# A change to a kernel

A Trainium2 kernel in raw Bass. Each change is traced through the code before it is run; then its result is given, and at the end why.

## The inputs

From the reference program:

~~~python
kernel_name = 'mk_prb_d1_jaxref_r8_58ccf2'
_drawn_inputs = setup_inputs
def setup_inputs(seed: int=0):
    np.random.seed(seed)
    _w = jnp.asarray
    def _L0_attn_setup():
        import jax, jax.numpy as jnp
        import numpy as np
        B, S, D = (2, 256, 256)
        N_HEADS, N_KV_HEADS = (16, 4)
        HEAD_DIM = D // N_HEADS
        def _apply_rope(xh, positions):
            Dh = xh.shape[-1]
            half = Dh // 2
            freqs = 1.0 / 10000.0 ** (jnp.arange(half, dtype=jnp.float32) / half)
            angles = positions[:, None].astype(jnp.float32) * freqs[None, :]
            cos, sin = (jnp.cos(angles), jnp.sin(angles))
            xp = xh.reshape(*xh.shape[:-1], half, 2)
            x0, x1 = (xp[..., 0], xp[..., 1])
            r0 = x0 * cos - x1 * sin
            r1 = x0 * sin + x1 * cos
            return jnp.stack([r0, r1], axis=-1).reshape(xh.shape)
        key = jax.random.key(seed)
        ks = jax.random.split(key, 5)
        x = jax.random.normal(ks[0], (B, S, D), dtype=jnp.float32)
        W_q = jax.random.normal(ks[1], (D, D), dtype=jnp.float32) * 0.02
        W_k = jax.random.normal(ks[2], (D, N_KV_HEADS * HEAD_DIM), dtype=jnp.float32) * 0.02
        W_v = jax.random.normal(ks[3], (D, N_KV_HEADS * HEAD_DIM), dtype=jnp.float32) * 0.02
        W_o = jax.random.normal(ks[4], (D, D), dtype=jnp.float32) * 0.02
        return {'x': x, 'W_q': W_q, 'W_k': W_k, 'W_v': W_v, 'W_o': W_o}
    _L0_attn_in = _L0_attn_setup()
    def _L0_ffn_setup():
        import jax, jax.numpy as jnp
        import numpy as np
        NUM_EXPERTS = 8
        TOP_K = 2
        HIDDEN = 256
        INTER = 256
        SWIGLU_LIMIT = 7.0
        BATCH, SEQ = (4, 256)
        key = jax.random.key(seed)
        k0, k1, k2, k3, k4 = jax.random.split(key, 5)
        x = jax.random.normal(k0, (BATCH, SEQ, HIDDEN), jnp.float32)
        Wr = jax.random.normal(k1, (HIDDEN, NUM_EXPERTS), jnp.float32) * 0.02
        Wg = jax.random.normal(k2, (NUM_EXPERTS, HIDDEN, INTER), jnp.float32) * 0.02
        Wu = jax.random.normal(k3, (NUM_EXPERTS, HIDDEN, INTER), jnp.float32) * 0.02
        Wd = jax.random.normal(k4, (NUM_EXPERTS, INTER, HIDDEN), jnp.float32) * 0.02
        return {'hidden_states': x, 'Wr': Wr, 'Wg': Wg, 'Wu': Wu, 'Wd': Wd}
    _L0_ffn_in = _L0_ffn_setup()
    _d = {'L0_attn_x': _L0_attn_in['x'], 'L0_attn_W_q': _L0_attn_in['W_q'], 'L0_attn_W_k': _L0_attn_in['W_k'], 'L0_attn_W_v': _L0_attn_in['W_v'], 'L0_attn_W_o': _L0_attn_in['W_o'], 'L0_ffn_Wr': _L0_ffn_in['Wr'], 'L0_ffn_Wg': _L0_ffn_in['Wg'], 'L0_ffn_Wu': _L0_ffn_in['Wu'], 'L0_ffn_Wd': _L0_ffn_in['Wd']}
    _x0 = _d['L0_attn_x']
    _d['L0_attn_x'] = jax.random.normal(jax.random.fold_in(jax.random.key(seed), 1), (2, 1024, 256), dtype=_x0.dtype)
    del _x0
    return _d
def setup_inputs(seed=0):
    import zlib
    import numpy as np
    out = dict(_drawn_inputs(seed))
    spreads = {}
    factors = {'L0_attn_W_q': 8.0,
     'L0_attn_W_k': 8.0,
     'L0_attn_W_v': 8.0,
     'L0_attn_W_o': 8.0,
     'L0_ffn_Wr': 5.458,
     'L0_ffn_Wg': 4.736,
     'L0_ffn_Wu': 4.683,
     'L0_ffn_Wd': 4.686}
    for name, (base, spread) in spreads.items():
        noise = np.random.default_rng([zlib.crc32(name.encode()), seed]).standard_normal(out[name].shape)
        drawn = base * np.exp(spread * noise) if base else spread * noise
        out[name] = jnp.asarray(drawn.astype(out[name].dtype))
    for name, factor in factors.items():
        out[name] = (out[name] * factor).astype(out[name].dtype)
    return out
~~~

## The kernel

This version passes the check below. Parts that the changes do not touch are left out, as marked.

~~~python
import math
from contextlib import ExitStack
import numpy as np
import concourse.bass as bass
from concourse import mybir
F32 = mybir.dt.float32
F32R = mybir.dt.float32r
BF16 = mybir.dt.bfloat16
I32 = mybir.dt.int32
U32 = mybir.dt.uint32
ALU = mybir.AluOpType
ACT = mybir.ActivationFunctionType
X_AXIS = mybir.AxisListType.X
P = 128
HD = 16
LN_EPS = 1e-5
CLAMP = 7.0
FAR = 3.0e38
def build(nc, x, w_q, w_k, w_v, w_o, w_r, w_g, w_u, w_d, cos_t, sin_t, out):
    B, S, D = x.shape
    C = D // P
    NH = w_q.shape[1] // HD
    KV = w_k.shape[1] // HD
    R = NH // KV
    E, _, F = w_g.shape
    NT = B * S // P
    ST_T = S // P
    G = B * KV
    HALF = S // 2
    KT = S // P
    QT = HALF // P
    TB = 4
    STACK = 4 * HD
    QUART = HALF // 2
    NB = 4
    KCOLS = HALF + QUART
    SLOTS = 2 * NT + E - 1
    STEPS = R // 2 * QT
    NI = 4 * STEPS
    NTAKEN = 3 * STEPS
    NV = KV * HD + E
    SW = SLOTS + SLOTS % 2
# ... lines 43 to 46 left out
    q_hl = nc.dram_tensor("q_hl", [B, NH, 2 * HD, S], F32, kind="Internal").ap()
    k_hl = nc.dram_tensor("k_hl", [B, 2, 2, KV * HD, 2 * HALF], F32, kind="Internal").ap()
    xn_d = nc.dram_tensor("xn_d", [NT * P, D], F32, kind="Internal").ap()
    rows_out = nc.dram_tensor("rows_out", [SLOTS * P, D], F32, kind="Internal").ap()
    with ExitStack() as ctx:
        def sb(name, shape, dt=F32):
            return ctx.enter_context(nc.sbuf_tensor(name, shape, dt))
        def sem(name):
            return ctx.enter_context(nc.semaphore(name))
# ... lines 56 to 58 left out
        KC = KV // 2
# ... lines 60 to 68 left out
        cos_s = sb("cos_s", [P, S])
# ... lines 70 to 90 left out
        def in_work(a, b):
            used[0] += a * b
            assert used[0] <= 2 * C * 2 * F
            return work[:, used[0] - a * b:used[0]].rearrange("p (a b) -> p a b", b=b)
# ... lines 95 to 127 left out
        def in_spare(n, width):
            return spare[:, n * width:(n + 1) * width]
        rows = [in_spare(i, D) for i in range(4)]
        rows_t = [in_spare(4 + i, D).rearrange("p (c n) -> p c n", c=C) for i in range(2)]
        act_g = [in_spare(6 + i, F) for i in range(2)]
        act_h = [in_spare(8 + i, F) for i in range(2)]
# ... lines 134 to 148 left out
        gain = [xn_t[0][:, i, :] for i in range(2)]
        larger = xn_t[1][:, 0, :]
# ... lines 151 to 156 left out
        bank = [ctx.enter_context(nc.psum_tensor(f"bank{i}", [P, 1024], F32)) for i in range(4)]
        def half_bank(i):
            return bank[i // 2][:, 512 * (i % 2):512 * (i % 2) + 512]
# ... lines 160 to 166 left out
        gu_ps = [half_bank(2), half_bank(3)]
        y_ps = [half_bank(7)[:, i * D:(i + 1) * D] for i in range(2)]
        idle_ps = half_bank(7)[:, 0:P]
        last_y_ps = gu_ps[SLOTS % 2][:, 0:D]
# ... lines 171 to 175 left out
        def side(o, s):
            return o.rearrange("p (n d) -> p n d", d=32)[:, :, HD * s:HD * (s + 1)]
# ... lines 178 to 191 left out
        vr_ready = sem("vr_ready")
        vr_taken = sem("vr_taken")
        pj_ready = sem("pj_ready")
        pj_copied = sem("pj_copied")
        swapped = sem("swapped")
        cos_done = sem("cos_done")
        sin_done = sem("sin_done")
        rope_done = sem("rope_done")
        hi_ready = sem("hi_ready")
        lo_ready = sem("lo_ready")
        qk_stored = [sem(f"qk_stored{m}") for m in range(NB)]
        route = sem("route")
        choices_ready = sem("choices_ready")
# ... lines 205 to 214 left out
        tokens_ready = sem("tokens_ready")
        rows_loaded = [sem(f"rows_loaded{i}") for i in range(4)]
        xt_ready = sem("xt_ready")
        rows_t_ready = sem("rows_t_ready")
        gu_ready = sem("gu_ready")
        silu_ready = sem("silu_ready")
        clip_done = sem("clip_done")
        act_ready = sem("act_ready")
        y_ready = sem("y_ready")
        y_copied = sem("y_copied")
        y_stored = [sem(f"y_stored{i}") for i in range(4)]
        q_loaded = [sem(f"q_loaded{i}") for i in range(4)]
        m_loaded = [sem(f"m_loaded{i}") for i in range(2)]
# ... lines 228 to 231 left out
        mx_scored = sem("mx_scored")
# ... lines 233 to 250 left out
        stored = [sem(f"stored{i}") for i in range(4)]
        BLOCKS = 2 * B
        PARTS = [(k, m) for b in range(B) for k, m in ((2 * b, 2), (2 * b + 1, 2), (2 * b, 0), (2 * b, 1), (2 * b + 1, 0), (2 * b + 1, 1))]
        NP = len(PARTS)
        VECTOR_COS = (3, 5, 7, 9, 11)
        AHEAD = 2
        PART_SLOTS = (1, 3, 5, 7, 9, 11, 14, 17, 20, 23, 26, 29)
        KEYS_LOAD, FIRST_LOAD, SECOND_LOAD = 11, 12, 16
        LATE_LOADS = {22: (0,), 25: (1,), 28: (2, 3), 30: (4, 5)}
        def part_rows(q):
            return P if PARTS[q][1] < 2 else KV * HD
        def vector_cos(q):
            return q in VECTOR_COS
        def projected(k, m):
            if m < 2:
                return xn_t[k][:, m, :]
            return rope_hi[k][:, :].bitcast(F32) if k < 2 else raw_k[k - 2]
        def stored_before(q):
            return sum(32 if PARTS[o][1] < 2 else 64 for o in range(q % NB, q, NB))
        def part_at(t):
            return PART_SLOTS.index(t) if t in PART_SLOTS else None
        FIRST_SHARED, SHARED = 16, 21
        def shared_with(t):
            n = t - FIRST_SHARED
            if not 0 <= n < SHARED:
                return []
            return list(range(2 * STEPS * n // SHARED, 2 * STEPS * (n + 1) // SHARED))
        def out_tiles(n):
            return (range(0, KT), range(KT, KT + QT), range(KT + QT, NT))[n]
        def max_bank(v, i):
            return first_mx_ps[i % 4] if v < 2 else mx_ps[(NI * v + i) % 3]
        def scored(v, i):
            return NI * v + i + 1
        def taken(v, n):
            return NTAKEN * v + n
        def key_block(kt):
            return kt // QT * QT + (3, 1, 2, 0)[kt % QT]
# ... lines 288 to 315 left out
            def load_q(g, h, i, heads=(0, 1)):
                b, kv = g // KV, g % KV
                src = q_hl[b].rearrange("(r k) d q -> k d r q", k=KV)[kv][:, :, h * HALF:(h + 1) * HALF]
                for s in heads:
                    for j in range(2):
                        rows_from = STACK * s + 2 * HD * j
                        sp.dma_start(qs[i][rows_from:rows_from + 2 * HD, :, :].bitcast(F32),
                                     src[:, s::2, :]).then_inc(q_loaded[i], 16)
            def twice(g, j, half, cols):
                kv = g % KV
                return k_hl[g // KV, half, j, HD * kv:HD * (kv + 1), cols].unsqueeze(1).to_broadcast(
                    [HD, 2, cols.stop - cols.start])
            def load_ka(g, p):
                for half in range(2):
                    for j in range(2):
                        low, high = 2 * HD * j, STACK + 2 * HD * j
                        sp.dma_start(ka[p][low:low + 2 * HD, half, :].bitcast(F32),
                                     twice(g, j, half, slice(QUART, KCOLS))).then_inc(ka_loaded[p], 16)
                        sp.dma_start(ka[p][high:high + 2 * HD, half, :].bitcast(F32),
                                     twice(g, j, half, slice(0, HALF))).then_inc(ka_loaded[p], 16)
            def load_kb(g, p):
                for half in range(2):
                    for j in range(4):
                        sp.dma_start(kb[p][2 * HD * j:2 * HD * (j + 1), half, :].bitcast(F32),
                                     twice(g, j % 2, half, slice(HALF - P, 2 * HALF - P))).then_inc(kb_loaded[p], 16)
            def load_m(i):
                for n in range(4):
                    to = ms[i][0:P:32, :, :].rearrange("s j (t c) -> s (j t) c", c=P)
                    sp.dma_start(to[:, :, 32 * n:32 * (n + 1)].bitcast(F32),
                                 m_turned[i][32 * n:32 * (n + 1), :]).then_inc(m_loaded[i], 16)
            def parts_stored(last):
                for q in range(max(0, last - NB + 1), last + 1):
                    sp.wait_ge(qk_stored[q % NB], stored_before(q + NB))
# ... lines 349 to 400 left out
        def _(pool):
# ... lines 402 to 436 left out
            for m in mx:
                pool.memset(m[:, 0:STEPS, 1:2], -FAR).then_inc(stacks_padded, 1)
            pool.sem_inc(o_t_free, 2)
            def gather_rows(t):
                pool.indirect_dma_start(
                    out=rows[t % 4], out_offset=None, in_=xn_d[:, :],
                    in_offset=bass.IndirectOffsetOnAxis(ap=token_of[:, t:t + 1], axis=0)).then_inc(rows_loaded[t % 4], 16)
            def times_cos(q):
                (k, m), n, rows_q = PARTS[q], q % NB, part_rows(q)
                if not vector_cos(q):
                    pool.wait_ge(pj_copied, 3 * k + m + 1)
                    if q >= NB:
                        pool.wait_ge(hi_ready, q - NB + 1)
                        pool.wait_ge(lo_ready, q - NB + 1)
                    pool.tensor_tensor(rope_a[n][0:rows_q, 0:HALF], projected(k, m)[0:rows_q, :],
                                       cos_s[0:rows_q, k % 2 * HALF:(k % 2 + 1) * HALF], ALU.mult).then_inc(cos_done, 1)
            def times_sin(q):
                (k, m), n, rows_q = PARTS[q], q % NB, part_rows(q)
                pool.wait_ge(swapped, q + 1)
                pool.tensor_tensor(rope_b[n][0:rows_q, :], rope_b[n][0:rows_q, :],
                                   sin_s[0:rows_q, k % 2 * HALF:(k % 2 + 1) * HALF], ALU.mult).then_inc(sin_done, 1)
            pool.wait_ge(small_loaded, 16 * 6)
            pool.wait_ge(xn_stored, 16 * 2 * B)
# ... lines 460 to 464 left out
            times_cos(1)
            times_sin(1)
            times_cos(2)
            for t in range(4, SLOTS):
                pool.wait_ge(xt_ready, t - 3)
                gather_rows(t)
                if part_at(t - 4) is not None and part_at(t - 4) + AHEAD < NP:
                    q = part_at(t - 4) + AHEAD
                    if q >= 3:
                        times_cos(q)
                    times_sin(q)
            def stage_v(g, p):
                pool.tensor_copy(v_st[p][:, :, 0:HD],
                                 v_all[:, (g // KV) * ST_T:(g // KV + 1) * ST_T, (g % KV) * HD:(g % KV + 1) * HD]).then_inc(v_staged, 1)
# ... lines 479 to 482 left out
            for i in range(4):
                pool.wait_ge(y_stored[i], 16 * len(range(i, SLOTS, 4)))
            def mix_tile(t):
                for k in range(2):
# ... lines 487 to 491 left out
                for k in range(2):
                    pool.tensor_scalar(y_got[k][:, :], y_got[k][:, :], gate[:, k, t:t + 1], None,
                                       ALU.mult).then_inc(mix, 1)
                pool.wait_ge(mix, 4 * t + 2)
                pool.tensor_tensor(y_got[0][:, :], y_got[0][:, :], y_got[1][:, :], ALU.add).then_inc(mix, 1)
# ... lines 497 to 499 left out
            MIX_UNITS = 12
            for u in range(2 * G - 1):
# ... lines 502 to 505 left out
                pool.tensor_tensor(side(o_n[h], g % 2), side(o_q, 0),
                                   rden[:, :].unsqueeze(2).to_broadcast([P, HALF // 32, HD]), ALU.mult).then_inc(divided, 1)
                if u < MIX_UNITS:
                    for t in range(u * NT // MIX_UNITS, (u + 1) * NT // MIX_UNITS):
# ... lines 510 to 518 left out
        def _(act):
            def by_chunk(w):
                return w.rearrange("(c p) n -> p c n", p=P)
# ... lines 522 to 524 left out
            act.dma_start(wqk[:, :, NH * HD:], by_chunk(w_k)).then_inc(small_loaded, 16)
            act.dma_start(cos_s[:, :], cos_t).then_inc(small_loaded, 16)
            act.dma_start(sin_s[:, :], sin_t).then_inc(small_loaded, 16)
            def copy_columns(k):
                for c in range(C):
                    act.wait_ge(tr_ready, C * k + c + 1)
                    act.activation(xn_t[k][:, c, :], tr_ps[c], ACT.Copy).then_inc(xn_t_ready, 1)
                act.wait_ge(xn_ready, 2 * (k + 1))
                act.dma_start(xn_d[k * TB * P:(k + 1) * TB * P, :].rearrange("(t p) d -> p t d", p=P),
                              xn[:, k * TB:(k + 1) * TB, :]).then_inc(xn_stored, 16)
# ... lines 535 to 548 left out
            def copy_projected(k):
                act.wait_ge(pj_ready, 3 * (k + 1))
                for m in range(3):
                    rows_m = (P, P, KV * HD)[m]
                    act.activation(projected(k, m)[0:rows_m, :], pj_ps[k][m][0:rows_m, :], ACT.Copy).then_inc(pj_copied, 1)
            expert_reg = act.alloc_register("act_expert")
            def take_weights(t):
                act.reg_load(expert_reg, slot_ei[0:1, bass.ds(t, 1)])
                e = act.snap(expert_reg, min_val=0, max_val=E - 1)
                act.activation(w_now[t % 2].rearrange("p c n -> p (c n)"),
                               wgu[:, e, :, :].rearrange("p c n -> p (c n)"), ACT.Copy).then_inc(weights_ready, 1)
            copy_projected(0)
            act.wait_ge(hot_tile_ready, 1)
            act.activation(in_tile[:, :, 1, :], hot_tile, ACT.Copy, scale=partition_no[:, 0:1]).then_inc(in_tile_ready, 1)
            copy_projected(1)
            act.wait_ge(experts_known, 1)
# ... lines 565 to 568 left out
            def high_part(q):
                n = q % NB
                act.wait_ge(rope_done, q + 1)
                if q >= NB:
                    act.wait_ge(qk_stored[n], stored_before(q))
                act.activation(rope_hi[n][:, :], rope_a[n][:, :], ACT.Copy).then_inc(hi_ready, 1)
            def take_gain(v, k):
                act.wait_ge(mx_scored, scored(v, 4 * k))
                act.activation(gain[k % 2], max_bank(v, 4 * k), ACT.Relu).then_inc(gain_ready, 1)
            def first_gains(steps):
                for n in steps:
                    take_gain(n // STEPS, n % STEPS)
            def expert(t, i, last=False, beside=()):
                act.wait_ge(gu_ready, t + 1)
                act.activation(act_g[i], gu_ps[i][:, 0:F], ACT.Silu).then_inc(silu_ready, 1)
                if not last:
                    act.wait_ge(xt_ready, t + 2)
                    act.activation(rows_t[1 - i].rearrange("p c n -> p (c n)"), xt_ps[1 - i],
                                   ACT.Copy).then_inc(rows_t_ready, 1)
                if t + 2 < SLOTS:
                    take_weights(t + 2)
                first_gains(beside)
            act.wait_ge(xt_ready, 1)
            act.activation(rows_t[0].rearrange("p c n -> p (c n)"), xt_ps[0],
                           ACT.Copy).then_inc(rows_t_ready, 1)
            def store_y(t, i):
                act.wait_ge(y_copied, t + 1)
                act.dma_start(rows_out[bass.ts(t, P), :], y_s[i]).then_inc(y_stored[i], 16)
# ... lines 597 to 607 left out
            def exps(u, first=False, ahead=True):
                for kt in range(KT):
                    s = KT * u + kt
                    if not first or kt >= 2:
                        act.wait_ge(products_done, s - 1)
                    for j in range(2):
                        act.wait_ge(st_ready, 2 * s + j + 1)
                        act.activation(probs[kt % 2][:, 2 * j:2 * j + 2, :].rearrange("p r q -> p (r q)"),
                                       st_ps[j][:, :], ACT.Exp, scale=1.0 / math.sqrt(HD)).then_inc(exp_done, 1)
                    if ahead:
                        take_gain(u + 2, kt)
# ... lines 619 to 622 left out
        def _(dve):
            dve.sem_inc(o_free, 1)
            for b in range(B):
                for h in range(2):
                    k = 2 * b + h
                    t0 = b * ST_T + h * TB
                    N_LN = 2
# ... lines 630 to 648 left out
                    nc.vector.scalar_tensor_tensor(neg_shift[h][:, :], mean_var[h][:, :, 0], -1.0, rstd[h][:, :],
                                                   ALU.mult, ALU.mult).then_inc(shift_ready, 1)
                    for j in range(TB // 2):
                        last = nc.vector.tensor_scalar(xn[:, t0 + j, :], xs[:, t0 + j, :], mean_var[h][:, j, 0:1],
# ... lines 653 to 663 left out
            def link(ins):
                ins.then_inc(route, 1)
                n_route[0] += 1
                dve.wait_ge(route, n_route[0])
# ... lines 668 to 670 left out
            def pick(lg, k):
                link(nc.vector.tensor_reduce(top[:, k, :], lg[:, :, :], X_AXIS, ALU.max))
                link(nc.vector.tensor_tensor(cand[:, :, :], lg[:, :, :],
                                             top[:, k, :].unsqueeze(2).to_broadcast([P, NT, E]), ALU.is_ge))
                link(nc.vector.scalar_tensor_tensor(cand[:, :, :], cand[:, :, :], -float(E), numbers,
                                                    ALU.mult, ALU.add))
                link(nc.vector.tensor_reduce(choice[:, k, :], cand[:, :, :], X_AXIS, ALU.min))
                link(nc.vector.tensor_tensor(onehot[:, k, :, :], cand[:, :, :],
                                             choice[:, k, :].unsqueeze(2).to_broadcast([P, NT, E]), ALU.is_equal))
# ... lines 680 to 708 left out
            def in_pairs(a):
                return a.rearrange("p n (a b) -> p n a b", b=2)
            def of_number(pairs, width):
                return pairs.unsqueeze(2).to_broadcast([P, pairs.shape[1], width // 2, 2])
            def of_column(row, count):
                return row.rearrange("p (a b) -> p a b", b=2).unsqueeze(1).to_broadcast([P, count, row.shape[1] // 2, 2])
# ... lines 715 to 717 left out
            nc.vector.tensor_tensor(in_pairs(in_tile[:, :, 0, :]), in_pairs(hot_tile), of_number(tile_first[:, :, :], SW),
                                    ALU.mult).then_inc(in_tile_ready, 1)
            for i in range(4):
                n = slice(8 * i, 8 * (i + 1))
                nc.vector.tensor_tensor(in_pairs(in_row[:, n, :]), of_number(place_row[:, n, :], P), of_column(row_no[:, :], 8),
                                        ALU.is_equal).then_inc(in_row_ready, 1)
            def rope_sum(q):
                if 1 <= q <= NP:
                    n, rows_q = (q - 1) % NB, part_rows(q - 1)
                    dve.wait_ge(cos_done, q)
                    dve.wait_ge(sin_done, q)
                    added = nc.vector.tensor_tensor(rope_a[n][0:rows_q, 0:HALF], rope_a[n][0:rows_q, 0:HALF],
                                                    rope_b[n][0:rows_q, :], ALU.add)
                    if PARTS[q - 1][1] < 2:
                        added.then_inc(rope_done, 1)
                    else:
                        added.then_inc(k_summed, 1)
                        dve.wait_ge(k_summed, sum(PARTS[o][1] == 2 for o in range(q)))
                        nc.vector.tensor_tensor(rope_a[n][rows_q:P, 0:QUART], rope_a[n][0:rows_q, 0:QUART],
                                                rope_a[n][0:rows_q, QUART:HALF], ALU.subtract)
                        nc.vector.tensor_tensor(rope_a[n][rows_q:P, QUART:HALF], rope_a[n][0:rows_q, QUART:HALF],
                                                rope_a[n][0:rows_q, P:P + QUART], ALU.subtract).then_inc(rope_done, 1)
            def rope_step(q):
                if 2 <= q <= NP + 1:
                    n = (q - 2) % NB
                    dve.wait_ge(hi_ready, q - 1)
                    dve.wait_ge(rope_done, q - 1)
                    if q >= NB + 2:
                        dve.wait_ge(qk_stored[n], stored_before(q - 2))
                    nc.vector.tensor_tensor(rope_lo[n], rope_a[n][:, :],
                                            rope_hi[n][:, :].bitcast(F32), ALU.subtract).then_inc(lo_ready, 1)
                if q < NP:
                    (k, m), n, rows_q = PARTS[q], q % NB, part_rows(q)
                    dve.wait_ge(pj_copied, 3 * k + m + 1)
                    if q >= NB:
                        dve.wait_ge(rope_done, q - NB + 1)
                    nc.vector.stream_shuffle(rope_b[n][0:rows_q, :], projected(k, m)[0:rows_q, :],
                                             [d ^ 1 for d in range(32)]).then_inc(swapped, 1)
                    if vector_cos(q):
                        if q >= NB:
                            dve.wait_ge(hi_ready, q - NB + 1)
                            dve.wait_ge(lo_ready, q - NB + 1)
                        nc.vector.tensor_tensor(rope_a[n][0:rows_q, 0:HALF], projected(k, m)[0:rows_q, :],
                                                cos_s[0:rows_q, k % 2 * HALF:(k % 2 + 1) * HALF], ALU.mult).then_inc(cos_done, 1)
            dve.wait_ge(inverse_ready, 1)
            link(nc.vector.tensor_copy(token_part[:, :], inverse_ps[:, 0:SLOTS]))
            nc.vector.tensor_tensor(token_of[:, :], inverse_ps[:, SW:SW + SLOTS], token_part[:, :], ALU.add).then_inc(tokens_ready, 1)
            link(nc.vector.tensor_tensor(slot_ge[:, :, :], ends[:, :].unsqueeze(1).to_broadcast([P, SLOTS, E]),
                                         slot_no[:, :, :], ALU.is_le))
            link(nc.vector.reduce_sum(slot_e[:, :], slot_ge[:, :, :], axis=X_AXIS))
            nc.vector.tensor_scalar(slot_ei[:, :], slot_e[:, :], float(E - 1), None, ALU.min).then_inc(experts_known, 1)
            rope_step(0)
            dve.wait_ge(gate_exp, 1)
            link(nc.vector.tensor_scalar(gate_t[:, 2, :], gate_t[:, 1, :], 1.0, None, ALU.add))
            link(nc.vector.reciprocal(gate[:, 0, :], gate_t[:, 2, :]))
            nc.vector.tensor_tensor(gate[:, 1, :], gate_t[:, 1, :], gate[:, 0, :], ALU.mult).then_inc(gates_ready, 1)
            def take_a(v, h, k):
                i = 4 * k + 1
                dve.wait_ge(mx_scored, scored(v, i))
                nc.vector.reduce_max(mx[h][:, STEPS + k, 0:1], max_bank(v, i), axis=X_AXIS).then_inc(mx_taken, 1)
            def take_b(v, h, k):
                i = 4 * k + 2
                dve.wait_ge(mx_scored, scored(v, i))
                nc.vector.reduce_max(mx[h][:, STEPS + k, 1:2], max_bank(v, i), axis=X_AXIS).then_inc(mx_taken, 1)
                dve.wait_ge(mx_scored, scored(v, i + 1))
                dve.wait_ge(gain_ready, STEPS * v + k + 1)
                nc.vector.tensor_tensor_reduce(larger, max_bank(v, i + 1), gain[k % 2], scale=1.0, scalar=-FAR,
                                               op0=ALU.add, op1=ALU.max,
                                               accum_out=mx[h][:, k, 0:1]).then_inc(mx_taken, 1)
            def join_maxima(v, h):
                dve.wait_ge(mx_taken, taken(v + 1, 0))
                nc.vector.tensor_reduce(neg_mx[:, :], mx[h][:, :, :], X_AXIS, ALU.max, negate=True).then_inc(neg_mx_ready, 1)
            def split_maxima(v, h):
                neg = neg_mx[:, :].rearrange("p (s n) -> p s n", s=2)
                halves = m_split[:, :].rearrange("p (s l n) -> p s l n", s=2, l=2)
                dve.wait_ge(neg_mx_ready, v + 1)
                if v:
                    dve.wait_ge(m_turned_ready, v)
                nc.vector.tensor_copy(halves[:, :, 0, :], neg).then_inc(m_hi_ready, 1)
                dve.wait_ge(m_hi_ready, v + 1)
                nc.vector.tensor_tensor(halves[:, :, 1, :], neg, halves[:, :, 0, :].bitcast(F32),
                                        ALU.subtract).then_inc(m_split_ready, 1)
            def turn_maxima(v, h):
                dve.wait_ge(m_split_ready, v + 1)
                if v >= 2:
                    dve.wait_ge(m_loaded[h], 64 * (v // 2))
                nc.vector.transpose(m_turned[h][:, :], m_split[:, :].bitcast(F32)).then_inc(m_turned_ready, 1)
            def first_max(n):
                v, k = n // STEPS, n % STEPS
                take_a(v, v, k)
                take_b(v, v, k)
                if v and k == 0:
                    turn_maxima(0, 0)
                if k == STEPS - 1:
                    join_maxima(v, v)
                    split_maxima(v, v)
            def expert(t, i):
                dve.wait_ge(silu_ready, t + 1)
                nc.vector.tensor_scalar(act_g[i], act_g[i], CLAMP, -CLAMP, ALU.min, ALU.max).then_inc(clip_done, 1)
                dve.wait_ge(clip_done, t + 1)
                if t >= 2:
                    dve.wait_ge(y_ready, t - 1)
                nc.vector.tensor_tensor(act_h[i], gu_ps[i][:, F:2 * F], act_g[i], ALU.mult).then_inc(act_ready, 1)
            def take_y(t, q, i, stores, y=None):
                dve.wait_ge(y_ready, t + 1)
                if stores is not None:
                    dve.wait_ge(y_stored[q], stores)
                nc.vector.tensor_copy(y_s[q], y_ps[i] if y is None else y).then_inc(y_copied, 1)
            for t in range(SLOTS):
                if t >= 2:
                    take_y(t - 2, (t - 2) % 4, t % 2, 16 * ((t - 2) // 4) if t >= 6 else None)
                expert(t, t % 2)
                for n in shared_with(t):
                    first_max(n)
                if t == 0:
                    rope_sum(1)
                    rope_step(1)
                if part_at(t) is not None:
                    rope_sum(part_at(t) + AHEAD)
                    rope_step(part_at(t) + AHEAD)
            for t in range(SLOTS - 2, SLOTS):
                take_y(t, t % 4, t % 2, 16 * (t // 4), last_y_ps if t == SLOTS - 1 else None)
            def turn_output(u, first=False):
                dve.wait_ge(products_done, KT * (u + 1))
                if not first:
                    dve.wait_ge(divided, u)
                nc.vector.transpose(o_q, o_ps).then_inc(o_free, 1)
            def invert_sums(u):
                dve.wait_ge(o_free, u + 2)
                nc.vector.reciprocal(rden[:, :], o_q.rearrange("p (n d) -> p n d", d=32)[:, :, HD]).then_inc(rden_ready, 1)
            def turn_back(g, h):
                dve.wait_ge(divided, 2 * g + h + 1)
                dve.wait_ge(o_t_free, g + h)
                nc.vector.transpose(o_t[h], o_n[h]).then_inc(attn_ready, 1)
# ... lines 852 to 875 left out
            def finish(n):
                for t in out_tiles(n):
                    dve.wait_ge(wo_ready, t + 1)
                    if t >= 4:
                        dve.wait_ge(stored[t % 4], 16 * (t // 4))
                    nc.vector.tensor_tensor(fin[t % 4], wo_ps[t % 3][:, 0:D], xs[:, t, :], ALU.add).then_inc(fin_ready, 1)
# ... lines 882 to 891 left out
            nc.vector.tensor_tensor(side(o_n[1], 1), side(o_q, 0),
                                    rden[:, :].unsqueeze(2).to_broadcast([P, HALF // 32, HD]), ALU.mult).then_inc(divided, 1)
            dve.wait_ge(divided, u + 2)
            nc.vector.transpose(attn_t[:, KC - 1, (B - 1) * S + HALF:B * S], o_n[1]).then_inc(attn_ready, 1)
            finish(2)
        @block.tensor
        def _(pe):
# ... lines 899 to 902 left out
            def columns(k):
                pe.wait_ge(xn_ready, 2 * (k + 1))
                for c in range(C):
                    if k:
                        pe.wait_ge(xn_t_ready, C * (k - 1) + c + 1)
                    for j in range(TB):
                        last = nc.tensor.transpose(tr_ps[c][:, j * P:(j + 1) * P],
                                                   xn[:, k * TB + j, c * P:(c + 1) * P], ident[:, :])
                    last.then_inc(tr_ready, 1)
# ... lines 912 to 925 left out
            def queries_keys(k, parts=(0, 1, 2)):
                for m in parts:
                    rows_m = (P, P, KV * HD)[m]
                    if k >= 2:
                        pe.wait_ge(pj_copied, 3 * (k - 2) + m + 1)
                    for c in range(C):
                        last = mm(pj_ps[k][m][0:rows_m, :], wqk[:, c, m * P:m * P + rows_m], xn_t[k][:, c, :],
                                  start=(c == 0), stop=(c == C - 1))
                    last.then_inc(pj_ready, 1)
# ... lines 935 to 952 left out
            def score_first(v, q, p, k):
                i, j, rows = 4 * k, k // QT, slice(k % QT * P, (k % QT + 1) * P)
                if v or k:
                    pe.wait_ge(mx_taken, taken(v, 3 * k - 1))
                low, high = max_bank(v, i), max_bank(v, i + 1)
                mm(low.rearrange("p (c n) -> p c n", c=2), qs[q][0:STACK, j, rows], ka[p][0:STACK, :, QUART:HALF],
                   start=True, stop=True).then_inc(mx_scored, 1)
                mm(high.rearrange("p (c n) -> p c n", c=2), qs[q][STACK:P, j, rows], ka[p][STACK:P, :, 0:QUART],
                   start=True, stop=True).then_inc(mx_scored, 1)
            def score_high(v, q, p, k, waited=False):
                i, j, rows = 4 * k + 2, k // QT, slice(k % QT * P, (k % QT + 1) * P)
                if (v or k) and not waited:
                    pe.wait_ge(mx_taken, taken(v, 3 * k))
                mm(max_bank(v, i).rearrange("p (c n) -> p c n", c=2), qs[q][STACK:P, j, rows], ka[p][STACK:P, :, QUART:HALF],
                   start=True, stop=True).then_inc(mx_scored, 1)
            def score_low(v, q, p, k):
                i, j, rows = 4 * k + 3, k // QT, slice(k % QT * P, (k % QT + 1) * P)
                pe.wait_ge(gain_ready, STEPS * v + k + 1)
                mm(max_bank(v, i).rearrange("p (c n) -> p c n", c=2), qs[q][0:STACK, j, rows], ka[p][0:STACK, :, 0:QUART],
                   start=True, stop=True).then_inc(mx_scored, 1)
            def score_second(v, q, p, k, waited=False):
                if (v or k) and not waited:
                    pe.wait_ge(mx_taken, taken(v, 3 * k))
                pe.wait_ge(gain_ready, STEPS * v + k + 1)
                score_high(v, q, p, k, True)
                score_low(v, q, p, k)
            def first_step(n):
                v, k = n // STEPS, n % STEPS
                if k == 0:
                    pe.wait_ge(q_loaded[v], 64)
                pe.wait_ge(mx_taken, taken(v, 3 * k))
                i, j, rows = 4 * k, k // QT, slice(k % QT * P, (k % QT + 1) * P)
                for n, (half, keys) in enumerate(((slice(0, STACK), slice(QUART, HALF)), (slice(STACK, P), slice(0, QUART)),
                                                  (slice(STACK, P), slice(QUART, HALF)), (slice(0, STACK), slice(0, QUART)))):
                    mm(max_bank(v, i + n).rearrange("p (c n) -> p c n", c=2), qs[v][half, j, rows], ka[0][half, :, keys],
                       start=True, stop=True).then_inc(mx_scored, 1)
            expert_reg = [pe.alloc_register(f"expert{i}") for i in range(4)]
            def load_expert(t, i):
                pe.reg_load(expert_reg[i], slot_ei[0:1, bass.ds(t, 1)])
            def expert_of(i):
                return pe.snap(expert_reg[i], min_val=0, max_val=E - 1)
            def to_columns(t, i):
                for c in range(C):
                    last = nc.tensor.transpose(xt_ps[i % 2][:, c * P:(c + 1) * P], rows[i][:, c * P:(c + 1) * P], ident[:, :])
                last.then_inc(xt_ready, 1)
            def gate_up(t, i):
                pe.wait_ge(weights_ready, t + 1)
                pe.wait_ge(rows_t_ready, t + 1)
                for f in range(2 * F // P):
                    for c in range(C):
                        last = mm(gu_ps[i % 2][:, f * P:(f + 1) * P], w_now[i % 2][:, c, f * P:(f + 1) * P], rows_t[i % 2][:, c, :],
                                  start=(c == 0), stop=(c == C - 1))
                last.then_inc(gu_ready, 1)
            def down(t, i, y=None):
                e = expert_of(i)
                if t and y is None:
                    pe.wait_ge(y_copied, t)
                pe.wait_ge(act_ready, t + 1)
                for c in range(C):
                    last = mm(y_ps[i % 2] if y is None else y, act_h[i % 2][:, c * P:(c + 1) * P], wdn[:, e, c, :],
                              start=(c == 0), stop=(c == C - 1))
                last.then_inc(y_ready, 1)
            def expert(t, i, loads, beside=()):
                last = t == SLOTS - 1
                gate_up(t, i)
                if not last:
                    load_expert(t + 1, (i + 1) % 4)
                    pe.wait_ge(rows_loaded[(i + 1) % 4], loads)
                    to_columns(t + 1, (i + 1) % 4)
                if t < 2:
                    queries_keys(2 * B - 1, [t + 1])
                for n in beside:
                    first_step(n)
                if t:
                    down(t - 1, (i - 1) % 4)
            pe.wait_ge(experts_known, 1)
# ... lines 1029 to 1039 left out
            down(SLOTS - 1, (SLOTS - 1) % 4, last_y_ps)
            def scores(q, v, p, kt, s, j, banks=None, parts=(0, 1)):
                if s is not None and parts[0] == 0:
                    pe.wait_ge(exp_done, 2 * (s - 1) + j + 1)
# ... lines 1044 to 1056 left out
            def values(p, kt, s, u, columns=slice(0, HALF)):
                if columns.start == 0:
                    pe.wait_ge(exp_done, 2 * (s + 1))
                    if kt == 0:
                        pe.wait_ge(o_free, u + 1)
                for r in range(R):
                    last = mm(o_ps[32 * r:32 * (r + 1), columns], v_st[p][:, key_block(kt), :], probs[kt % 2][:, r, columns],
                              start=(kt == 0 and columns.start == 0), stop=(kt == KT - 1), skip_group_check=True)
                if columns.stop == HALF:
                    last.then_inc(products_done, 1)
            def values_between(q, kv, p, kt, s, u, score):
                scores(q, kv, p, kt + 1, s + 1, 1, None, (0,))
                score_high(*score)
                if kt == 0 and u % 2 == 0:
                    pe.wait_ge(v_staged, u // 2 + 1)
                values(p, kt, s, u, slice(0, P))
                score_low(*score)
                scores(q, kv, p, kt + 1, s + 1, 1, None, (1,))
                values(p, kt, s, u, slice(P, HALF))
# ... lines 1076 to 1078 left out
            scores(0, 0, 0, 0, None, 0)
            pe.wait_ge(y_copied, SLOTS)
            scores(0, 0, 0, 0, None, 1)
            def project_tile(t, chunks):
# ... lines 1083 to 1098 left out
            def project(n, kt):
                jobs = [(t, c) for t in out_tiles(n) for c in range(KC)]
                for t, c in jobs[len(jobs) * kt // KT:len(jobs) * (kt + 1) // KT]:
                    project_tile(t, [c])
# ... lines 1103 to 1145 left out
def rope_tables(seq):
    half = HD // 2
    freqs = (np.float32(1.0) / np.power(np.float32(10000.0), np.arange(half, dtype=np.float32) / np.float32(half))).astype(np.float32)
    angles = np.arange(seq, dtype=np.float32)[:, None] * freqs[None, :]
    dims = np.arange(P) % HD
    sign = np.where(dims % 2 == 0, -1.0, 1.0).astype(np.float32)
    cos_t = np.cos(angles)[:, dims // 2].T
    sin_t = np.sin(angles)[:, dims // 2].T * sign[:, None]
    return np.ascontiguousarray(cos_t, np.float32), np.ascontiguousarray(sin_t, np.float32)
NAMES = ["L0_attn_x", "L0_attn_W_q", "L0_attn_W_k", "L0_attn_W_v", "L0_attn_W_o",
         "L0_ffn_Wr", "L0_ffn_Wg", "L0_ffn_Wu", "L0_ffn_Wd"]
def kernel(**inputs):
    import concourse.bacc as bacc
    from concourse.bass_utils import run_bass_kernel_spmd
    nc = bacc.Bacc("TRN2", target_bir_lowering=False, num_devices=1)
    arrays = {f"in_{n}": np.ascontiguousarray(inputs[n]) for n in NAMES}
    seq = arrays["in_L0_attn_x"].shape[1]
    arrays["rope_cos"], arrays["rope_sin"] = rope_tables(seq)
    args = [nc.dram_tensor(n, a.shape, F32, kind="ExternalInput").ap() for n, a in arrays.items()]
    out = nc.dram_tensor("out", arrays["in_L0_attn_x"].shape, F32, kind="ExternalOutput").ap()
    build(nc, *args, out)
    r = run_bass_kernel_spmd(nc, [arrays], core_ids=[0])
    return r.results[0]["out"]
~~~

## The check

Each version is built for the chip and then run in the instruction-level simulator with its race detector on. The run must end, and the outputs must be finite and agree with the reference within bounds. A version can fail by a data race, a semaphore race, a deadlock, NaN or inf, wrong values, a read of memory that it has not written, or a refusal by the build. The simulator fills memory that was never written with NaN and refuses most reads of bytes that still belong to an earlier tile. The race detector takes semaphore waits and drains, with what follows from them, as order. Queue order serves between TensorE's matmuls and transposes, except in the row-tile case below; on another engine it does not order a compute instruction's write after an earlier compute instruction's read, whatever the distance. It also counts as data races, when nothing orders them, two engines on one PSUM bank and 32-partition quadrant, reads included; two matmuls from different row tiles of one tiling mode into one bank and quadrant; and two Pool instructions in which different Q7 cores both read or both write the same 16 partitions, the cores being counted from each operand's start partition. A wait on an engine's compute instruction covers its earlier compute instructions. Most reads of SBUF or PSUM bytes last written under another tensor's name are refused, padding included.

## Change 1, to the kernel above

~~~diff
--- before.py
+++ after.py
@@ -195,6 +195,7 @@
         pj_copied = sem("pj_copied")
         swapped = sem("swapped")
         cos_done = sem("cos_done")
+        vector_cos_done = sem("vector_cos_done")
         sin_done = sem("sin_done")
         rope_done = sem("rope_done")
         hi_ready = sem("hi_ready")
@@ -218,7 +219,6 @@
         rows_t_ready = sem("rows_t_ready")
         gu_ready = sem("gu_ready")
         silu_ready = sem("silu_ready")
-        clip_done = sem("clip_done")
         act_ready = sem("act_ready")
         y_ready = sem("y_ready")
         y_copied = sem("y_copied")
@@ -254,7 +254,7 @@
         NP = len(PARTS)
         VECTOR_COS = (3, 5, 7, 9, 11)
         AHEAD = 2
-        PART_SLOTS = (1, 3, 5, 7, 9, 11, 14, 17, 20, 23, 26, 29)
+        PART_SLOTS = (1, 3, 5, 7, 9, 11, 13, 15, 19, 24, 29, 34)
         KEYS_LOAD, FIRST_LOAD, SECOND_LOAD = 11, 12, 16
         LATE_LOADS = {22: (0,), 25: (1,), 28: (2, 3), 30: (4, 5)}
         def part_rows(q):
@@ -468,8 +468,8 @@
             for t in range(4, SLOTS):
                 pool.wait_ge(xt_ready, t - 3)
                 gather_rows(t)
-                if part_at(t - 4) is not None and part_at(t - 4) + AHEAD < NP:
-                    q = part_at(t - 4) + AHEAD
+                if part_at(t - 5) is not None and part_at(t - 5) + AHEAD < NP:
+                    q = part_at(t - 5) + AHEAD
                     if q >= 3:
                         times_cos(q)
                     times_sin(q)
@@ -579,12 +579,12 @@
                 for n in steps:
                     take_gain(n // STEPS, n % STEPS)
             def expert(t, i, last=False, beside=()):
-                act.wait_ge(gu_ready, t + 1)
-                act.activation(act_g[i], gu_ps[i][:, 0:F], ACT.Silu).then_inc(silu_ready, 1)
                 if not last:
                     act.wait_ge(xt_ready, t + 2)
                     act.activation(rows_t[1 - i].rearrange("p c n -> p (c n)"), xt_ps[1 - i],
                                    ACT.Copy).then_inc(rows_t_ready, 1)
+                act.wait_ge(gu_ready, t + 1)
+                act.activation(act_g[i], gu_ps[i][:, 0:F], ACT.Silu).then_inc(silu_ready, 1)
                 if t + 2 < SLOTS:
                     take_weights(t + 2)
                 first_gains(beside)
@@ -724,7 +724,11 @@
             def rope_sum(q):
                 if 1 <= q <= NP:
                     n, rows_q = (q - 1) % NB, part_rows(q - 1)
-                    dve.wait_ge(cos_done, q)
+                    by_vector = sum(vector_cos(o) for o in range(q))
+                    if vector_cos(q - 1):
+                        dve.wait_ge(vector_cos_done, by_vector)
+                    else:
+                        dve.wait_ge(cos_done, q - by_vector)
                     dve.wait_ge(sin_done, q)
                     added = nc.vector.tensor_tensor(rope_a[n][0:rows_q, 0:HALF], rope_a[n][0:rows_q, 0:HALF],
                                                     rope_b[n][0:rows_q, :], ALU.add)
@@ -737,7 +741,7 @@
                                                 rope_a[n][0:rows_q, QUART:HALF], ALU.subtract)
                         nc.vector.tensor_tensor(rope_a[n][rows_q:P, QUART:HALF], rope_a[n][0:rows_q, QUART:HALF],
                                                 rope_a[n][0:rows_q, P:P + QUART], ALU.subtract).then_inc(rope_done, 1)
-            def rope_step(q):
+            def rope_low_part(q):
                 if 2 <= q <= NP + 1:
                     n = (q - 2) % NB
                     dve.wait_ge(hi_ready, q - 1)
@@ -746,6 +750,7 @@
                         dve.wait_ge(qk_stored[n], stored_before(q - 2))
                     nc.vector.tensor_tensor(rope_lo[n], rope_a[n][:, :],
                                             rope_hi[n][:, :].bitcast(F32), ALU.subtract).then_inc(lo_ready, 1)
+            def rope_swap(q):
                 if q < NP:
                     (k, m), n, rows_q = PARTS[q], q % NB, part_rows(q)
                     dve.wait_ge(pj_copied, 3 * k + m + 1)
@@ -758,7 +763,7 @@
                             dve.wait_ge(hi_ready, q - NB + 1)
                             dve.wait_ge(lo_ready, q - NB + 1)
                         nc.vector.tensor_tensor(rope_a[n][0:rows_q, 0:HALF], projected(k, m)[0:rows_q, :],
-                                                cos_s[0:rows_q, k % 2 * HALF:(k % 2 + 1) * HALF], ALU.mult).then_inc(cos_done, 1)
+                                                cos_s[0:rows_q, k % 2 * HALF:(k % 2 + 1) * HALF], ALU.mult).then_inc(vector_cos_done, 1)
             dve.wait_ge(inverse_ready, 1)
             link(nc.vector.tensor_copy(token_part[:, :], inverse_ps[:, 0:SLOTS]))
             nc.vector.tensor_tensor(token_of[:, :], inverse_ps[:, SW:SW + SLOTS], token_part[:, :], ALU.add).then_inc(tokens_ready, 1)
@@ -766,7 +771,7 @@
                                          slot_no[:, :, :], ALU.is_le))
             link(nc.vector.reduce_sum(slot_e[:, :], slot_ge[:, :, :], axis=X_AXIS))
             nc.vector.tensor_scalar(slot_ei[:, :], slot_e[:, :], float(E - 1), None, ALU.min).then_inc(experts_known, 1)
-            rope_step(0)
+            rope_swap(0)
             dve.wait_ge(gate_exp, 1)
             link(nc.vector.tensor_scalar(gate_t[:, 2, :], gate_t[:, 1, :], 1.0, None, ALU.add))
             link(nc.vector.reciprocal(gate[:, 0, :], gate_t[:, 2, :]))
@@ -775,15 +780,20 @@
                 i = 4 * k + 1
                 dve.wait_ge(mx_scored, scored(v, i))
                 nc.vector.reduce_max(mx[h][:, STEPS + k, 0:1], max_bank(v, i), axis=X_AXIS).then_inc(mx_taken, 1)
-            def take_b(v, h, k):
+            def take_high(v, h, k):
                 i = 4 * k + 2
                 dve.wait_ge(mx_scored, scored(v, i))
                 nc.vector.reduce_max(mx[h][:, STEPS + k, 1:2], max_bank(v, i), axis=X_AXIS).then_inc(mx_taken, 1)
-                dve.wait_ge(mx_scored, scored(v, i + 1))
+            def take_low(v, h, k):
+                i = 4 * k + 3
+                dve.wait_ge(mx_scored, scored(v, i))
                 dve.wait_ge(gain_ready, STEPS * v + k + 1)
-                nc.vector.tensor_tensor_reduce(larger, max_bank(v, i + 1), gain[k % 2], scale=1.0, scalar=-FAR,
+                nc.vector.tensor_tensor_reduce(larger, max_bank(v, i), gain[k % 2], scale=1.0, scalar=-FAR,
                                                op0=ALU.add, op1=ALU.max,
                                                accum_out=mx[h][:, k, 0:1]).then_inc(mx_taken, 1)
+            def take_b(v, h, k):
+                take_high(v, h, k)
+                take_low(v, h, k)
             def join_maxima(v, h):
                 dve.wait_ge(mx_taken, taken(v + 1, 0))
                 nc.vector.tensor_reduce(neg_mx[:, :], mx[h][:, :, :], X_AXIS, ALU.max, negate=True).then_inc(neg_mx_ready, 1)
@@ -805,7 +815,10 @@
             def first_max(n):
                 v, k = n // STEPS, n % STEPS
                 take_a(v, v, k)
-                take_b(v, v, k)
+                take_high(v, v, k)
+            def first_low(n):
+                v, k = n // STEPS, n % STEPS
+                take_low(v, v, k)
                 if v and k == 0:
                     turn_maxima(0, 0)
                 if k == STEPS - 1:
@@ -813,30 +826,33 @@
                     split_maxima(v, v)
             def expert(t, i):
                 dve.wait_ge(silu_ready, t + 1)
-                nc.vector.tensor_scalar(act_g[i], act_g[i], CLAMP, -CLAMP, ALU.min, ALU.max).then_inc(clip_done, 1)
-                dve.wait_ge(clip_done, t + 1)
                 if t >= 2:
                     dve.wait_ge(y_ready, t - 1)
-                nc.vector.tensor_tensor(act_h[i], gu_ps[i][:, F:2 * F], act_g[i], ALU.mult).then_inc(act_ready, 1)
+                nc.vector.scalar_tensor_tensor(act_h[i], act_g[i], CLAMP, gu_ps[i][:, F:2 * F],
+                                               ALU.min, ALU.mult).then_inc(act_ready, 1)
             def take_y(t, q, i, stores, y=None):
                 dve.wait_ge(y_ready, t + 1)
                 if stores is not None:
                     dve.wait_ge(y_stored[q], stores)
                 nc.vector.tensor_copy(y_s[q], y_ps[i] if y is None else y).then_inc(y_copied, 1)
             for t in range(SLOTS):
-                if t >= 2:
-                    take_y(t - 2, (t - 2) % 4, t % 2, 16 * ((t - 2) // 4) if t >= 6 else None)
                 expert(t, t % 2)
+                for n in shared_with(t - 1):
+                    first_low(n)
+                if t >= 1:
+                    take_y(t - 1, (t - 1) % 4, (t - 1) % 2, 16 * ((t - 1) // 4) if t >= 5 else None)
+                if t == 0:
+                    rope_sum(1)
+                    rope_low_part(1)
+                    rope_swap(1)
+                if part_at(t) is not None:
+                    rope_sum(part_at(t) + AHEAD)
+                    rope_low_part(part_at(t) + AHEAD)
+                if part_at(t - 1) is not None:
+                    rope_swap(part_at(t - 1) + AHEAD)
                 for n in shared_with(t):
                     first_max(n)
-                if t == 0:
-                    rope_sum(1)
-                    rope_step(1)
-                if part_at(t) is not None:
-                    rope_sum(part_at(t) + AHEAD)
-                    rope_step(part_at(t) + AHEAD)
-            for t in range(SLOTS - 2, SLOTS):
-                take_y(t, t % 4, t % 2, 16 * (t // 4), last_y_ps if t == SLOTS - 1 else None)
+            take_y(SLOTS - 1, (SLOTS - 1) % 4, 0, 16 * ((SLOTS - 1) // 4), last_y_ps)
             def turn_output(u, first=False):
                 dve.wait_ge(products_done, KT * (u + 1))
                 if not first:
@@ -1013,12 +1029,15 @@
                               start=(c == 0), stop=(c == C - 1))
                 last.then_inc(y_ready, 1)
             def expert(t, i, loads, beside=()):
-                last = t == SLOTS - 1
-                gate_up(t, i)
-                if not last:
+                if t == 0:
+                    gate_up(t, i)
+                if t < SLOTS - 1:
                     load_expert(t + 1, (i + 1) % 4)
+                    pe.wait_ge(rows_t_ready, t + 1)
                     pe.wait_ge(rows_loaded[(i + 1) % 4], loads)
                     to_columns(t + 1, (i + 1) % 4)
+                if t:
+                    gate_up(t, i)
                 if t < 2:
                     queries_keys(2 * B - 1, [t + 1])
                 for n in beside:
~~~

### Trace

1. The diff, hunk by hunk.
 - Adds semaphore `vector_cos_done` and drops `clip_done`.
 - `PART_SLOTS` becomes (1,3,5,7,9,11,13,15,19,24,29,34).
 - Pool multiplies parts on `part_at(t - 5)` instead of `t - 4`.
 - ACT `expert`: the `rows_t[1 - i]` copy out of `xt_ps` moves before Silu.
 - `rope_sum` chooses `vector_cos_done` or `cos_done`.
 - `rope_step` splits into `rope_low_part` and `rope_swap`, and Vector's cosine product increments the new semaphore.
 - `take_b` splits into `take_high` and `take_low`. `first_max` loses the low part to `first_low`.
 - DVE `expert`: one `scalar_tensor_tensor` replaces clip and multiply.
 - DVE slot loop: `take_y(t - 1)` after `expert(t)`, `first_low` one slot late, swap one slot late, one tail `take_y`.
 - PE `expert`: `to_columns(t + 1)` precedes `gate_up(t)` for t > 0, with a `rows_t_ready` wait.

2. Constants. B=2, S=1024, D=256, so NT=16, E=8, SLOTS=39. R=4, QT=4, STEPS=8, NI=32, NTAKEN=24, NP=12.

3. Cosine counts. Parts 3, 5, 7, 9 and 11 are Vector's. For part 4, q=5, `by_vector`=1, and the wait is `cos_done >= 4`, met by parts 0, 1, 2, 4. Part 10: q=11, `by_vector`=4, wait 7, parts 0,1,2,4,6,8,10. Part 3: `vector_cos_done >= 1`; part 11: 5. Part 0's product is in left-out Pool lines, and the old count of 1 for part 0 needed it too. Each semaphore now has one incrementing engine, so no mixture of increments can meet a wait.

4. Does anything still use `clip_done`? The printed uses are the declaration, the increment and the wait, all removed. The new operation computes min(act_g, 7) * up. Silu never goes below about -0.28, so the missing lower clip at -7 changes nothing. Operands: `act_g[i]` in SBUF, `gu_ps[i][:, F:2 * F]` as the sole PSUM input, fp32 output in SBUF. That is legal, and the argument order matches the `neg_shift` call.

5. Buffers around Silu. ACT rewrites `act_g[i]` at t+2 after `gu_ready >= t+3`. PE reaches `gate_up(t+2)` only after `down(t)`, which waited `act_ready >= t+1`, so DVE's reads of `act_g[i]` and `gu_ps[i]` are finished. DVE still waits `silu_ready`, keeping the two readers off one bank. `act_h[i]` is rewritten after `y_ready >= t-1`, which is `down(t-2)`. Closed.

6. Can ACT overwrite `rows_t[1 - i]` while `gate_up(t-1)` reads it? The copy waits `xt_ready >= t+2`, incremented by `to_columns(t+1)` in PE `expert(t)`, behind `gate_up(t-1)` in `expert(t-1)`. The Trainium skill's TensorE page says matmuls start and complete in program order, so the wait covers it. For t=0, `rows_t[1]` has no earlier gate_up reader.

7. `xt_ps`: its placement is left out, perhaps both halves in one bank. `to_columns(t+1)` now goes first, but `pe.wait_ge(rows_t_ready, t + 1)` waits for ACT's copy of slot t, so neither half is being read. At t=0 the wait sits in both places. Even with one bank there is no conflict. Pool's gather into `rows[t % 4]` waits `xt_ready >= t-3`, the transpose of slot t-4.

8. Does a cycle arise between PE and ACT? ACT `expert(t)` first needs `to_columns(t+1)`. That needs `rows_t_ready >= t+1`, produced in ACT `expert(t-1)`, and the gathered row. `gate_up(t)` then needs `weights_ready >= t+1`, from `take_weights(t)` in ACT `expert(t-2)`. `w_now[t % 2]` is overwritten after `gu_ready >= t+1`. No cycle.

9. y path. At t=1 `take_y(0)` waits `y_ready >= 1`, from `down(0)` in PE `expert(1)`, which needs `act_ready >= 1`. In general `down(t-1)` needs `y_copied >= t-1`, supplied by `take_y(t-2)` one DVE slot earlier. At t=5, `y_stored[0] >= 16` is slot 0's store. The tail takes slot 38 into `y_s[2]` with 16*9=144: slots 2, 6, ..., 34 make nine stores. `last_y_ps` is `gu_ps[1]`, last used by slot 37, and slot 38 uses `gu_ps[0]`. ACT's `store_y` placement is left out, but every copy is now made a slot earlier.

10. Maxima. `shared_with(16)` is empty, `shared_with(17)` is [0], and `shared_with(36)` is [15]; no slot has more than one. Slot 17: DVE runs `take_a` and `take_high` for step 0. Slot 18: after `expert(18)` it runs `first_low(0)`. If the printed `beside` argument follows `shared_with`, PE's `first_step(1)` waits `mx_taken >= 3` after `gate_up(18)`; `expert(18)` on DVE needs only that gate_up, so it reaches `first_low(0)`. `take_y(17)` follows and needs `down(17)`, behind `first_step`, already released. The last `first_low(15)` falls at t=37, inside the loop.

11. Counts there keep the order a, high, low. After n=7, `mx_taken` is 24 and `join_maxima(0, 0)` passes; `first_max(8)` comes after it, and `first_low(8)` turns maxima whose split is done. `gain[k % 2]` is rewritten after `mx_scored` of step k+2, whose PE wait covers the low take of step k+1, hence of step k.

12. Rope. With index p at slot s, DVE sums part p+1 and makes the low of part p at s, then swaps p+2 at s+1. Pool does p+2 at iteration s+5, after `xt_ready >= s+2`, available in PE `expert(s)`. The sum of p+2 comes at least two slots after s. Index 0: slot 1, swap at 2, Pool iteration 6, sum at 3. Middle, index 7: slot 15, swap of part 9 at 16, Pool iteration 20, sum at 19. Last, index 9: slot 24, swap of part 11 at 25, Pool iteration 29, sum at 29. Index 11 at slot 34 makes the low of part 11. Pool's gather of row s+6 may wait for the swap at s+1, and that row is needed only in PE `expert(s+5)`.

13. Reuse of `rope_a[n]` still waits hi and lo of q-4; `rope_b[n]` waits `rope_done >= q-3`. At DVE slot 0, `rope_swap(1)` releases Pool's `times_sin(1)`. For a Vector part, `vector_cos_done` is a real wait between producer and in-place sum.

14. Does `gain` in `xn_t[0]`, or `larger` in `xn_t[1][:, 0, :]`, hit unread projections? They hold parts 2, 3 and 4, swapped by slots 2, 4 and 6; the sum of part 4 is at slot 7, and the first shared step is at 17. Sum waits on `cos_done` and `sin_done`, and `rope_done` to ACT, carry the order.

15. Loads. Stores and loads on SP are partly left out. By slot 16, indices up to 7 are past, above the six parts of batch 0. LATE_LOADS at 28 and 30 now precede index 10 or 11; whether their targets need those parts or alias `raw_k` is not printed. No printed line makes this fail.

16. Every printed edge closes. The riskiest new access is the transpose into `xt_ps` ahead of `gate_up(t)`, closed by `pe.wait_ge(rows_t_ready, t + 1)`. What remains is the left-out SP and ACT order against the later part slots. The forecast is a pass.

Verdict before the run: it passes the check (chance of passing: 81 in 100).

### Result

The version passed the check. It also gave the right result on a Trainium2 chip.

## Why change 1 passed

A near version failed with a semaphore race:

~~~text
SemaphoreRace: DVE (I-2898) waits for semaphore $122 cos_done >= 4, which can be met by DVE (I-2890) (incremented it to 4) and also by Pool (I-620) (incremented it to 5): on hardware the wait may pass after either.
~~~

From that version to this one:

~~~diff
--- before.py
+++ after.py
@@ -196,4 +196,5 @@
         swapped = sem("swapped")
         cos_done = sem("cos_done")
+        vector_cos_done = sem("vector_cos_done")
         sin_done = sem("sin_done")
         rope_done = sem("rope_done")
@@ -724,5 +725,9 @@
                 if 1 <= q <= NP:
                     n, rows_q = (q - 1) % NB, part_rows(q - 1)
-                    dve.wait_ge(cos_done, q)
+                    by_vector = sum(vector_cos(o) for o in range(q))
+                    if vector_cos(q - 1):
+                        dve.wait_ge(vector_cos_done, by_vector)
+                    else:
+                        dve.wait_ge(cos_done, q - by_vector)
                     dve.wait_ge(sin_done, q)
                     added = nc.vector.tensor_tensor(rope_a[n][0:rows_q, 0:HALF], rope_a[n][0:rows_q, 0:HALF],
@@ -759,5 +764,5 @@
                             dve.wait_ge(lo_ready, q - NB + 1)
                         nc.vector.tensor_tensor(rope_a[n][0:rows_q, 0:HALF], projected(k, m)[0:rows_q, :],
-                                                cos_s[0:rows_q, k % 2 * HALF:(k % 2 + 1) * HALF], ALU.mult).then_inc(cos_done, 1)
+                                                cos_s[0:rows_q, k % 2 * HALF:(k % 2 + 1) * HALF], ALU.mult).then_inc(vector_cos_done, 1)
             dve.wait_ge(inverse_ready, 1)
             link(nc.vector.tensor_copy(token_part[:, :], inverse_ps[:, 0:SLOTS]))
~~~

Vector makes the cosine product for parts 3, 5, 7, 9 and 11, and Pool for the rest. `rope_sum` must know that its own part's product is finished. In the near version both engines incremented `cos_done`, and Vector waited `dve.wait_ge(cos_done, q)`. The message says the wait for 4 can be met by Vector's increment to 4 or by Pool's to 5. By count, 4 is part 3 on Vector and 5 is likely part 4 in Pool's `times_cos`. No printed wait places that Pool product after Vector's product of part 3 or after Vector's wait, so the total could reach 4 without part 3.

This version gives Vector `vector_cos_done` and waits for `by_vector` or `q - by_vector`. For q=4 that is `vector_cos_done >= 1`, for q=5 `cos_done >= 4`. Each semaphore has one incrementing engine, and the counts follow its order. The rule is that an increment which the wait does not count, and which could meet it in place of one that it counts, must be ordered after the wait or after the increments that it counts.

On a chip an early pass would likely not matter here: the Trainium skill's VectorE page says a same-engine read after write needs a semaphore or an intervening operation, and the operations of `expert(5)` and `take_y(4)` stand between Vector's product of part 3 and its sum.

The kernel before the change also shared `cos_done` and passed: there `dve.wait_ge(clip_done, t + 1)` in Vector's `expert(4)`, between its product of part 3 and the wait for 4, had already shown Vector that this product was finished.

The trace in hindsight. The forecast was right. Step 3 decided it: "Each semaphore now has one incrementing engine". Its counts recount correctly, 4 for q=5, 7 for q=11 and 5 for part 11. It named the danger of the shared total only in passing, as a "mixture of increments" that could meet a wait, and did not work through which increments could mix.

Step 9 is false in "every copy is now made a slot earlier": slot 38's copy stays after the loop, as before; the copies of slots 0 to 37 moved a slot earlier.

Steps 7, 9, 10 and 15 touched left-out lines: the placement of `xt_ps`, of `store_y`, the `beside` argument, and the SP loads. The result settles in the checker that those orders hold, and this version also gave the right result on a chip.

To carry over. When work on one semaphore is split between two engines, check that each wait's total can be reached only by the increments it is meant for. If nothing orders the other engine's uncounted increment after the wait or after the increments that it counts, a count per engine keeps the wait exact.
